# Bottom-MLP schedule: folding the closing pair of table passes into the MLP loops on ScalarE and TensorE

A Trainium2 kernel in raw Bass, reviewed for correctness before it was run.

## The reference

~~~python
import numpy as np
import jax
import jax.numpy as jnp
def _softmax(x, axis=-1):
    return jax.nn.softmax(x, axis=axis)
def _gelu(x):
    return jax.nn.gelu(x, approximate=True)
def _silu(x):
    return jax.nn.silu(x)
def _sigmoid(x):
    return jax.nn.sigmoid(x)
def _layernorm(x, axis=-1, eps=1e-05):
    m = jnp.mean(x, axis=axis, keepdims=True)
    v = jnp.var(x, axis=axis, keepdims=True)
    return (x - m) / jnp.sqrt(v + eps)
def _scatter_add(tgt, idx, src, axis=0):
    return tgt.at[idx].add(src)
def _segment_sum(src, seg, n):
    return jax.ops.segment_sum(src, seg, n)
kernel_name = 'mk_rec_standalone_d1_rec_r8_165e10'
def setup_inputs(seed: int=0):
    np.random.seed(seed)
    _w = jnp.asarray
    def _rec_inputs():
        import jax
        import jax.numpy as jnp
        _rk = jax.random.key(seed)
        r_dense_x = -0.00338568 + 1.0005 * jax.random.normal(jax.random.fold_in(_rk, 1), (2048, 13), jnp.float32)
        r_sparse_off = jax.random.randint(jax.random.fold_in(_rk, 2), (26, 2048), 0, 2048, jnp.int32)
        return (r_dense_x, r_sparse_off)
    r_dense_x, r_sparse_off = _rec_inputs()
    def _L0_rec_setup():
        import jax, jax.numpy as jnp
        import numpy as np
        NUM_SPARSE = 26
        EMB_ROWS = 12500
        D = 64
        B = 2048
        NUM_DENSE = 13
        NUM_FEA = NUM_SPARSE + 1
        def _emb_bag_sum(table, idx, off):
            seg = jnp.searchsorted(off, jnp.arange(idx.shape[0]), side='right') - 1
            return jax.ops.segment_sum(table[idx], seg, num_segments=off.shape[0])
        def _forward(dense_x, sparse_off, sparse_idx, emb_tables, W_bot0, b_bot0, W_bot1, b_bot1, W_bot2, b_bot2, W_top0, b_top0, W_top1, b_top1, W_top2, b_top2):
            x = jax.nn.relu(dense_x @ W_bot0 + b_bot0)
            x = jax.nn.relu(x @ W_bot1 + b_bot1)
            x = jax.nn.relu(x @ W_bot2 + b_bot2)
            pooled = jax.vmap(_emb_bag_sum)(emb_tables, sparse_idx, sparse_off)
            T = jnp.concatenate([x[:, None, :], jnp.transpose(pooled, (1, 0, 2))], axis=1)
            Z = jnp.einsum('bik,bjk->bij', T, T)
            li, lj = np.triu_indices(NUM_FEA, k=1)
            z = jnp.concatenate([x, Z[:, li, lj]], axis=1)
            y = jax.nn.relu(z @ W_top0 + b_top0)
            y = jax.nn.relu(y @ W_top1 + b_top1)
            y = y @ W_top2 + b_top2
            return jax.nn.sigmoid(y[:, 0])
        key = jax.random.key(seed)
        ks = jax.random.split(key, 12)
        inp = {}
        inp['dense_x'] = jax.random.normal(ks[0], (B, NUM_DENSE), dtype=jnp.float32)
        inp['sparse_off'] = jnp.tile(jnp.arange(B, dtype=jnp.int64)[None, :], (NUM_SPARSE, 1))
        inp['sparse_idx'] = jax.random.randint(ks[1], (NUM_SPARSE, B), 0, EMB_ROWS, dtype=jnp.int64)
        inp['emb_tables'] = jax.random.uniform(ks[2], (NUM_SPARSE, EMB_ROWS, D), dtype=jnp.float32, minval=-0.01, maxval=0.01)
        def lin(k, fan_in, fan_out):
            lim = (6.0 / (fan_in + fan_out)) ** 0.5
            return jax.random.uniform(k, (fan_in, fan_out), dtype=jnp.float32, minval=-lim, maxval=lim)
        inp['W_bot0'] = lin(ks[3], NUM_DENSE, 512)
        inp['b_bot0'] = jnp.zeros((512,), jnp.float32)
        inp['W_bot1'] = lin(ks[4], 512, 256)
        inp['b_bot1'] = jnp.zeros((256,), jnp.float32)
        inp['W_bot2'] = lin(ks[5], 256, D)
        inp['b_bot2'] = jnp.zeros((D,), jnp.float32)
        inter = NUM_FEA * (NUM_FEA - 1) // 2 + D
        inp['W_top0'] = lin(ks[6], inter, 512)
        inp['b_top0'] = jnp.zeros((512,), jnp.float32)
        inp['W_top1'] = lin(ks[7], 512, 256)
        inp['b_top1'] = jnp.zeros((256,), jnp.float32)
        inp['W_top2'] = lin(ks[8], 256, 1)
        inp['b_top2'] = jnp.zeros((1,), jnp.float32)
        return inp
    _L0_rec_all = _L0_rec_setup()
    _L0_rec_in = {k: v for k, v in _L0_rec_all.items() if k in ('sparse_idx', 'emb_tables', 'W_bot0', 'b_bot0', 'W_bot1', 'b_bot1', 'W_bot2', 'b_bot2', 'W_top0', 'b_top0', 'W_top1', 'b_top1', 'W_top2', 'b_top2')}
    del _L0_rec_all
    return {'r_dense_x': r_dense_x, 'r_sparse_off': r_sparse_off, 'L0_rec_sparse_idx': _L0_rec_in['sparse_idx'], 'L0_rec_emb_tables': _L0_rec_in['emb_tables'], 'L0_rec_W_bot0': _L0_rec_in['W_bot0'], 'L0_rec_b_bot0': _L0_rec_in['b_bot0'], 'L0_rec_W_bot1': _L0_rec_in['W_bot1'], 'L0_rec_b_bot1': _L0_rec_in['b_bot1'], 'L0_rec_W_bot2': _L0_rec_in['W_bot2'], 'L0_rec_b_bot2': _L0_rec_in['b_bot2'], 'L0_rec_W_top0': _L0_rec_in['W_top0'], 'L0_rec_b_top0': _L0_rec_in['b_top0'], 'L0_rec_W_top1': _L0_rec_in['W_top1'], 'L0_rec_b_top1': _L0_rec_in['b_top1'], 'L0_rec_W_top2': _L0_rec_in['W_top2'], 'L0_rec_b_top2': _L0_rec_in['b_top2']}
def reference(r_dense_x, r_sparse_off, L0_rec_sparse_idx, L0_rec_emb_tables, L0_rec_W_bot0, L0_rec_b_bot0, L0_rec_W_bot1, L0_rec_b_bot1, L0_rec_W_bot2, L0_rec_b_bot2, L0_rec_W_top0, L0_rec_b_top0, L0_rec_W_top1, L0_rec_b_top1, L0_rec_W_top2, L0_rec_b_top2):
    import jax
    import jax.numpy as jnp
    def _L0_rec_ref(dense_x, sparse_off, sparse_idx, emb_tables, W_bot0, b_bot0, W_bot1, b_bot1, W_bot2, b_bot2, W_top0, b_top0, W_top1, b_top1, W_top2, b_top2):
        import jax, jax.numpy as jnp
        import numpy as np
        NUM_SPARSE = 26
        EMB_ROWS = 12500
        D = 64
        B = 2048
        NUM_DENSE = 13
        NUM_FEA = NUM_SPARSE + 1
        def _emb_bag_sum(table, idx, off):
            seg = jnp.searchsorted(off, jnp.arange(idx.shape[0]), side='right') - 1
            return jax.ops.segment_sum(table[idx], seg, num_segments=off.shape[0])
        def _forward(dense_x, sparse_off, sparse_idx, emb_tables, W_bot0, b_bot0, W_bot1, b_bot1, W_bot2, b_bot2, W_top0, b_top0, W_top1, b_top1, W_top2, b_top2):
            x = jax.nn.relu(dense_x @ W_bot0 + b_bot0)
            x = jax.nn.relu(x @ W_bot1 + b_bot1)
            x = jax.nn.relu(x @ W_bot2 + b_bot2)
            pooled = jax.vmap(_emb_bag_sum)(emb_tables, sparse_idx, sparse_off)
            T = jnp.concatenate([x[:, None, :], jnp.transpose(pooled, (1, 0, 2))], axis=1)
            Z = jnp.einsum('bik,bjk->bij', T, T)
            li, lj = np.triu_indices(NUM_FEA, k=1)
            z = jnp.concatenate([x, Z[:, li, lj]], axis=1)
            y = jax.nn.relu(z @ W_top0 + b_top0)
            y = jax.nn.relu(y @ W_top1 + b_top1)
            y = y @ W_top2 + b_top2
            return jax.nn.sigmoid(y[:, 0])
        return _forward(dense_x, sparse_off, sparse_idx, emb_tables, W_bot0, b_bot0, W_bot1, b_bot1, W_bot2, b_bot2, W_top0, b_top0, W_top1, b_top1, W_top2, b_top2)
    y = _L0_rec_ref(r_dense_x, r_sparse_off, L0_rec_sparse_idx, L0_rec_emb_tables, L0_rec_W_bot0, L0_rec_b_bot0, L0_rec_W_bot1, L0_rec_b_bot1, L0_rec_W_bot2, L0_rec_b_bot2, L0_rec_W_top0, L0_rec_b_top0, L0_rec_W_top1, L0_rec_b_top1, L0_rec_W_top2, L0_rec_b_top2)
    return y
_drawn_inputs = setup_inputs
def setup_inputs(seed=0):
    import zlib
    import numpy as np
    out = dict(_drawn_inputs(seed))
    spreads = {'L0_rec_b_bot0': (0.0, 0.8),
     'L0_rec_b_bot1': (0.0, 0.8),
     'L0_rec_b_bot2': (0.0, 2.0),
     'L0_rec_b_top0': (0.0, 0.467),
     'L0_rec_b_top1': (0.0, 0.8)}
    factors = {'r_dense_x': 6.814,
     'L0_rec_emb_tables': 8.0,
     'L0_rec_W_bot0': 6.688,
     'L0_rec_W_bot1': 5.025,
     'L0_rec_W_bot2': 5.611,
     'L0_rec_W_top2': 3.123}
    for name, (base, spread) in spreads.items():
        noise = np.random.default_rng([zlib.crc32(name.encode()), seed]).standard_normal(out[name].shape)
        drawn = base * np.exp(spread * noise) if base else spread * noise
        out[name] = jnp.asarray(drawn.astype(out[name].dtype))
    for name, factor in factors.items():
        out[name] = (out[name] * factor).astype(out[name].dtype)
    return out
~~~

## The kernel before

This version passed the check below.

~~~python
from contextlib import ExitStack
import concourse.bass as bass
from concourse import mybir
F32 = mybir.dt.float32
BF16 = mybir.dt.bfloat16
F16 = mybir.dt.float16
I32 = mybir.dt.int32
ALU = mybir.AluOpType
ACT = mybir.ActivationFunctionType
AX = mybir.AxisListType
P = 128
T = 26
FEA = T + 1
ROWS = 12500
D = 64
B = 2048
NB = B // P
HALF = B // 2
STEPS = 2 * NB - 1
DENSE, H0, H1 = 13, 512, 256
Y0, Y1 = 512, 256
CH = 256
NCH = B // CH
HCH = CH // 2
QUAD = 4
FPAD = 32
PAD = FPAD - FEA
NJ = (T - PAD + QUAD - 1) // QUAD
SUB = 4
UNITS = HCH // (SUB * QUAD)
GB = 2 * SUB * QUAD
BANK = 512
BEATS = 8
ROWS_LEFT = NB + NB // 2 - 1
LAG = NB - 2
def build(nc, off, idx, tables, xT, Wb0, bb0, Wb1, bb1, Wb2, bb2, Wt0, bt0, Wt1, bt1, Wt2, bt2, out):
    with ExitStack() as ctx:
        def sb(name, shape, dt=F32):
            return ctx.enter_context(nc.sbuf_tensor(name, shape, dt))
        def sem(name):
            return ctx.enter_context(nc.semaphore(name))
        featT = sb("featT", [P, FEA * HALF])
        wt0 = sb("wt0", [P, NJ, Y0])
        z = sb("z", [P, 2, NJ, 2, HCH])
        x_sb = sb("x_sb", [DENSE, B])
        still = sb("still", [P, 2, GB, FPAD])
        moving = sb("moving", [P, 2, GB // QUAD, 2, QUAD, T])
        NR = NB * D
        loop = sb("loop", [P, 2 * NR + 16 * P + NR])
        ge_lo = sb("ge_lo", [P, NB, P], BF16)
        eq_hi = sb("eq_hi", [P, NB, NB], BF16)
        lt_hi = sb("lt_hi", [P, NB, NB], BF16)
        lo_all = sb("lo_all", [P, (T + 1) * NB], F16)
        hi_all = sb("hi_all", [P, (T + 1) * NB], F16)
        lo_slot = sb("lo_slot", [P, NB])
        idx_all = sb("idx_all", [P, (T + 2) * NB], I32)
        idx_slot = sb("idx_slot", [P, 2, NB], I32)
        seg = sb("seg", [P, 2, NB])
        k_row = sb("k_row", [1, T * 32], I32)
        ident = sb("ident", [P, P])
        iota_l = sb("iota_l", [P, P], BF16)
        ones = sb("ones", [P, P], BF16)
        zeros = sb("zeros", [P, P], BF16)
        iota_h = sb("iota_h", [P, NB])
        bag_base = sb("bag_base", [P, NB])
        wt2 = sb("wt2", [P, Y1 // P])
        bias = sb("bias", [P, 16])
        cb0, cb1, cb2, ct0, ct1, ct2 = 0, 4, 6, 7, 11, 13
        def parts(tile, *widths):
            at, found = 0, []
            for w in widths:
                found.append(tile[:, at:at + w])
                at += w
            return found
        rows, member, pooled = parts(loop, 2 * NR, 16 * P, NR)
        rows = rows.rearrange("p (a r) -> p a r", a=2)
        member = member.rearrange("p (s b) -> p s b", b=P)
        top0, top1, wt1, y_out = parts(loop, Y0 // P * CH, Y1 // P * CH, Y0 // P * Y1, 2 * CH)
        top0 = top0.rearrange("p (m c) -> p m c", c=CH)
        top1 = top1.rearrange("p (m c) -> p m c", c=CH)
        wt1 = wt1.rearrange("p (k n) -> p k n", n=Y1)
        early = z[:, :, :, :, :].rearrange("p s n h b -> p (s n h b)")
        wb0, wb1, wb2, hid0 = parts(early, H0, H0 // P * H1, H1 // P * D, H0 // P * CH)
        hid1 = still[:, :, :, :].rearrange("p s b f -> p (s b f)")[:, 0:H1 // P * CH]
        wb1 = wb1.rearrange("p (k n) -> p k n", n=H1)
        wb2 = wb2.rearrange("p (k n) -> p k n", n=D)
        hid0 = hid0.rearrange("p (m c) -> p m c", c=CH)
        hid1 = hid1.rearrange("p (m c) -> p m c", c=CH)
        wb0 = wb0[0:DENSE, :]
        late = featT[:, (FEA - 8) * HALF:]
        TN = T * NB
        PW = STEPS + LAG
        (thr_raw, thr_i, lo_i, hi_i, idx_raw, idx_base, passed, block_end, k_of_step, k_int, off0, thr) = parts(
            late, B, TN, TN, TN, TN, TN, (NB - 1) * PW, NB, 32, 32, 1, B + 1)
        thr_raw, thr_i, lo_i, hi_i, idx_raw, idx_base, k_int = (
            x.bitcast(I32) for x in (thr_raw, thr_i, lo_i, hi_i, idx_raw, idx_base, k_int))
        thr_raw, passed, k_of_step, k_int, off0, thr = (x[0:T, :] for x in (thr_raw, passed, k_of_step, k_int, off0, thr))
        ps = ctx.enter_context(nc.psum_tensor("ps", [P, 8 * BANK], F32))
        def bank(n, k=1):
            return ps[:, n * BANK:(n + k) * BANK]
        COUNTS = bank(3)[:, 0:NB]
        ACC = (0, 4)
        off_in, idx_in, w_in, x_in = sem("off_in"), sem("idx_in"), sem("w_in"), sem("x_in")
        top_in = sem("top_in")
        consts_ready = sem("consts_ready")
        pool_step = sem("pool_step")
        dve_step = sem("dve_step")
        idx_ready = sem("idx_ready")
        thr_ready = sem("thr_ready")
        thr_turned = sem("thr_turned")
        digit_ready = sem("digit_ready")
        hot_ready = sem("hot_ready")
        counts_ready = sem("counts_ready")
        seg_ready = sem("seg_ready")
        kint_ready = sem("kint_ready")
        krow_in = sem("krow_in")
        slot_ready = sem("slot_ready")
        rows_in = [[sem(f"rows_in_{par}{h}") for h in "ab"] for par in ("even_", "odd_")]
        member_ready = sem("member_ready")
        member_used = sem("member_used")
        acc_read = sem("acc_read")
        turned = sem("turned")
        turned_read = sem("turned_read")
        mlp_made = sem("mlp_made")
        mlp_read = sem("mlp_read")
        zeros_ready = sem("zeros_ready")
        staged = sem("staged")
        gram_made = sem("gram_made")
        gram_act = sem("gram_act")
        gram_dve = sem("gram_dve")
        spare_act = sem("spare_act")
        spare_dve = sem("spare_dve")
        x_placed = sem("x_placed")
        top_made = sem("top_made")
        top_read = sem("top_read")
        out_done = [sem("out_done_a"), sem("out_done_b")]
        pool_held, dve_held, pe_held = sem("pool_held"), sem("dve_held"), sem("pe_held")
        block = ctx.enter_context(nc.Block())
        def stair_registers(engine_type, t):
            _, ks = nc.values_load_multi_w_load_instructions(
                k_row[0:1, bass.ds(t * 32, STEPS)], engines=(engine_type,), min_val=0, max_val=NB - 1,
                skip_runtime_bounds_check_because="k is a count of at most 15 blocks")
            return [nc.s_assert_within(k, max(0, s - NB + 1), min(NB - 1, s),
                                       skip_runtime_bounds_check_because="the staircase stays within the blocks")
                    for s, k in enumerate(ks)]
        def beat_steps(u):
            return range(4 * u, min(4 * u + 4, STEPS))
        def each_chunk(engine, do):
            do(0, 0, True, False)
            with engine.Fori(0, NCH // 2 - 1) as i:
                do(2 * i + 1, 1, False, False)
                do(2 * i + 2, 0, False, False)
            do(NCH - 1, 1, False, True)
        def copy_unit(eng, copy, cs, spare, done, c, slot, u):
            unit, par, col = UNITS * c + u, u % 2, u * SUB * QUAD
            eng.wait_ge(gram_made, unit + 5)
            banks = ps[:, (4 + 2 * par) * BANK:(6 + 2 * par) * BANK].rearrange("p (g h j) -> p h g j", h=2, g=SUB)
            def z_of(bag):
                return z[:, slot, :, :, col + bag:col + SUB * QUAD:QUAD].rearrange("p n h g -> p h g n")
            for bag in cs:
                last = copy(z_of(bag)[0:FPAD], banks[32 * bag:32 * bag + 32, :, :, bag * T:bag * T + NJ])
            last.then_inc(spare, 1)
            for m in (1, 2, 3, 0):
                if m == 0:
                    eng.wait_ge(spare, unit + 1)
                r = FPAD if m else FEA
                n = len(range(1 + PAD + m, FEA, QUAD))
                for bag in cs:
                    first = bag * T + PAD + m
                    last = copy(z_of(bag)[32 * m:32 * m + r, :, :, 0:n],
                                banks[32 * bag:32 * bag + r, :, :, first:first + (n - 1) * QUAD + 1:QUAD])
            last.then_inc(done, 1)
        def bags_of(at, rows_of, first, end):
            return featT[rows_of, first * HALF:end * HALF].rearrange("p (f b) -> p b f", b=HALF)[
                :, bass.ds(at, GB)]
        def stage_still(copy, at, slot, first, end):
            copy(still[:, slot, :, first:end], bags_of(at, slice(0, P), first, end))
            if first == 0:
                copy(still[:, slot, :, FEA:], bags_of(at, slice(0, P), 0, PAD))
        def stage_moving(copy, at, slot, half, first, end):
            first = max(first, 1)
            rows_of = slice(D * half, D * half + D)
            return copy(moving[rows_of, slot, :, half, :, first - 1:end - 1],
                        bags_of(at, rows_of, first, end).rearrange("p (g b) f -> p g b f", b=QUAD))
        def gram_unit(c, u):
            pe, unit = nc.tensor, UNITS * c + u
            if u % 2 == 0:
                pe.wait_ge(staged, UNITS // 2 * c + (u // 2 + 1))
            pe.wait_ge(gram_act, unit + 1)
            pe.wait_ge(gram_dve, unit + 1)
            slot = u // 2 % 2
            for g in range(SUB):
                group = SUB * (u % 2) + g
                at = (4 + 2 * (u % 2)) * BANK + 2 * P * g
                last = pe.matmul(ps[:, at:at + 2 * P].rearrange("p (h j) -> p h j", h=2)[:, :, 0:QUAD * T],
                                 still[:, slot, QUAD * group:QUAD * (group + 1)].rearrange("p b f -> p (b f)"),
                                 moving[:, slot, group].rearrange("p h b f -> p h (b f)"), start=True, stop=True)
            last.then_inc(gram_made, 1)
        MLP_FROM = T // 2 - 1 - NCH
        MLP_TILES = (0, 1, 2, 3), (4, 5, 6)
        @block.sync
        def _(sp):
            sp.dma_start(idx_raw, idx).then_inc(idx_in, 16)
            sp.dma_start(thr_raw, off).then_inc(off_in, 16)
            sp.dma_start(x_sb[:, :], xT).then_inc(x_in, 16)
            sp.dma_start(wb0, Wb0).then_inc(x_in, 16)
            sp.dma_start(wb1, Wb1.rearrange("(k p) n -> p k n", p=P)).then_inc(x_in, 16)
            sp.dma_start(wb2, Wb2.rearrange("(k p) n -> p k n", p=P)).then_inc(x_in, 16)
            for col, vec, n, w in ((cb0, bb0, H0, P), (cb1, bb1, H1, P), (cb2, bb2, D, D),
                                   (ct0, bt0, Y0, P), (ct1, bt1, Y1, P), (ct2, bt2, 1, 1)):
                sp.dma_start(bias[0:w, col:col + n // w], vec).then_inc(w_in, 16)
            sp.dma_start(wt2[:, :], Wt2).then_inc(w_in, 16)
            sp.dma_start(wt0[:, :, :], Wt0).then_inc(w_in, 16)
            sp.wait_ge(kint_ready, 1)
            sp.dma_start(k_row[0:1, :].rearrange("a (t s) -> a t s", t=T), k_int).then_inc(krow_in, 16)
            sp.wait_ge(turned_read, T + 2)
            sp.dma_start(wt1, Wt1.rearrange("(k p) n -> p k n", p=P)).then_inc(top_in, 16)
            answer = out.rearrange("a (h c b) -> a c h b", h=2, c=NCH)
            for c in range(NCH):
                sp.wait_ge(top_read, 7 * (c + 2))
                sp.dma_start(answer[:, c], y_out[0:1, (c % 2) * CH:(c % 2 + 1) * CH].rearrange(
                    "a (h b) -> a h b", h=2)).then_inc(out_done[c % 2], 16)
            for done in out_done:
                sp.wait_ge(done, 16 + 16 * NCH // 2)
        W_IN = 8 * 16
        @block.gpsimd
        def _(pool):
            g = nc.gpsimd
            small = dict(channel_multiplier=0, allow_small_or_imprecise_dtypes=True)
            g.iota(idx_base, [[ROWS, T], [0, NB]], base=0, channel_multiplier=0).then_inc(consts_ready, 1)
            g.memset(ident[:, :], 0.0).then_inc(pool_step, 1)
            pool.wait_ge(pool_step, 1)
            g.affine_select(out=ident[:, :], in_=ident[:, :], compare_op=ALU.not_equal, fill=1.0, base=0,
                            pattern=[[-1, P]], channel_multiplier=1).then_inc(consts_ready, 1)
            g.iota(block_end, [[P, NB]], base=P, **small).then_inc(consts_ready, 1)
            g.iota(iota_l[:, :], [[1, P]], base=0, **small).then_inc(consts_ready, 1)
            g.iota(iota_h[:, :], [[1, NB]], base=0, **small).then_inc(consts_ready, 1)
            g.iota(bag_base[:, :], [[P, NB]], base=0, **small).then_inc(consts_ready, 1)
            g.memset(ones[:, :], 1.0).then_inc(consts_ready, 1)
            g.memset(zeros[:, :], 0.0).then_inc(consts_ready, 1)
            table_rows = tables.rearrange("t r d -> (t r) d")
            with pool.Fori(0, T // 2) as it:
                for par in range(2):
                    for h in range(2):
                        pool.wait_ge(slot_ready, 4 * it + 2 * par + h + 1)
                        pool.sem_inc(pool_held, 1)
                        for k in range(h * NB // 2, (h + 1) * NB // 2):
                            g.indirect_dma_start(
                                rows[:, par, k * D:(k + 1) * D], None, table_rows,
                                bass.IndirectOffsetOnAxis(ap=idx_slot[:, par, k:k + 1], axis=0),
                            ).then_inc(rows_in[par][h], 16)
            g.memset(moving[0:D, :, :, 1], 0.0).then_inc(pool_step, 1)
            g.memset(moving[D:P, :, :, 0], 0.0).then_inc(pool_step, 1)
            pool.wait_ge(pool_step, 3)
            pool.wait_ge(turned_read, T + 1)
            g.memset(z[32:D, :, NJ - 1], 0.0).then_inc(zeros_ready, 1)
        CONSTS = 8
        @block.vector
        def _(dve):
            v = nc.vector
            chain = [0]
            def link(ins):
                chain[0] += 1
                ins.then_inc(dve_step, 1)
                dve.wait_ge(dve_step, chain[0])
            dve.wait_ge(idx_in, 16)
            dve.wait_ge(consts_ready, 1)
            v.memset(idx_all[:, TN:], 0)
            v.tensor_tensor(idx_all[:, 0:TN], idx_raw, idx_base, ALU.add).then_inc(idx_ready, 1)
            v.memset(pooled, 0.0).then_inc(acc_read, 1)
            dve.wait_ge(off_in, 16)
            v.memset(lo_all[:, TN:], 0.0)
            v.memset(hi_all[:, TN:], 0.0)
            v.memset(thr[:, 0:1], 0.0)
            v.memset(thr[:, B:B + 1], float(B))
            v.tensor_copy(off0, thr_raw[:, 0:1])
            link(v.tensor_copy(thr[:, 1:B], thr_raw[:, 1:B]))
            s = B // 2
            while s:
                n = B // (2 * s)
                mid = thr[:, s:s + (n - 1) * 2 * s + 1:2 * s]
                left = thr[:, 0:(n - 1) * 2 * s + 1:2 * s]
                right = thr[:, 2 * s:2 * s + (n - 1) * 2 * s + 1:2 * s]
                link(v.tensor_tensor(mid, mid, left, ALU.max))
                link(v.tensor_tensor(mid, mid, right, ALU.min))
                s //= 2
            link(v.tensor_scalar(off0, off0, 0.0, None, ALU.max))
            v.tensor_tensor(thr[:, 0:1], off0, thr[:, 1:2], ALU.min).then_inc(thr_ready, 1)
            dve.wait_ge(consts_ready, CONSTS)
            table = passed.rearrange("p (k j) -> p k j", k=NB - 1)
            v.memset(table[:, :, 0:LAG + 1], 0.0)
            v.memset(table[:, :, LAG + NB:], 1.0)
            starts = thr[:, P:B:P].rearrange("p (k j) -> p k j", k=1).broadcast_to([T, NB - 1, NB - 1])
            ends = block_end[0:T, 0:NB - 1].rearrange("p (k j) -> p k j", j=1).broadcast_to([T, NB - 1, NB - 1])
            link(v.tensor_tensor(table[:, :, LAG + 1:LAG + NB], starts, ends, ALU.is_ge))
            diagonal = passed[:, LAG:LAG + (NB - 1) * (PW - 1)].rearrange("p (k s) -> p s k", k=NB - 1)
            v.memset(k_int, 0)
            link(v.tensor_reduce(k_of_step[:, 0:STEPS], diagonal[:, 0:STEPS, :], AX.X, ALU.add))
            v.tensor_copy(k_int[:, 0:STEPS], k_of_step[:, 0:STEPS]).then_inc(kint_ready, 1)
            dve.wait_ge(thr_turned, 1)
            link(v.tensor_copy(thr_i.rearrange("p (t c) -> p c t", t=T),
                               bank(0)[:, 0:TN].rearrange("p (c t) -> p c t", t=T)))
            link(v.tensor_scalar(lo_i, thr_i, P - 1, None, ALU.bitwise_and))
            link(v.tensor_scalar(hi_i, thr_i, 7, None, ALU.arith_shift_right))
            link(v.tensor_copy(lo_all[:, 0:TN], lo_i))
            link(v.tensor_copy(hi_all[:, 0:TN], hi_i))
            def digits(t):
                hi = hi_all[:, bass.ds(t * NB, NB)].rearrange("p (c h) -> p c h", h=1).broadcast_to([P, NB, NB])
                io = iota_h[:, :].rearrange("p (c h) -> p c h", c=1).broadcast_to([P, NB, NB])
                v.tensor_tensor(eq_hi[:, :, :], hi, io, ALU.is_equal)
                v.tensor_tensor(lt_hi[:, :, :], hi, io, ALU.is_lt)
                v.tensor_copy(lo_slot[:, :], lo_all[:, bass.ds(t * NB, NB)]).then_inc(digit_ready, 1)
                dve.wait_ge(digit_ready, t + 1)
                dve.sem_inc(dve_held, 1)
            def low_digit(c):
                return v.tensor_scalar(ge_lo[:, c, :], iota_l[:, :], lo_slot[:, c:c + 1], None, ALU.is_ge)
            def find_seg(par, t):
                dve.wait_ge(counts_ready, t + 1)
                v.tensor_scalar(seg[:, par, :], COUNTS, -1.0, None, ALU.add).then_inc(seg_ready, 1)
            digits(0)
            for c in range(NB):
                last = low_digit(c)
            last.then_inc(hot_ready, 1)
            find_seg(0, 0)
            def table_sums(par, t):
                ks = stair_registers(mybir.EngineType.DVE, t)
                dve.wait_ge(seg_ready, t + 1)
                dve.sem_inc(dve_held, 1)
                for u in range(BEATS):
                    s1 = beat_steps(u)[-1]
                    seen = STEPS * t + STEPS + (s1 - 16) + 1 if s1 >= 16 else STEPS * t + min(s1 + 16, STEPS - 1) + 1
                    dve.wait_ge(member_used, seen)
                    dve.sem_inc(dve_held, 1)
                    for s in beat_steps(u):
                        last = v.tensor_scalar(member[:, s % 16, :], iota_l[:, :], bag_base[:, bass.ds(ks[s] * -1 + s, 1)],
                                               seg[:, par, bass.ds(ks[s], 1)], ALU.add, ALU.is_equal)
                    last.then_inc(member_ready, 1)
                    if u == 0:
                        digits(t + 1)
                    for c in range(4 * u, min(4 * u + 4, NB)):
                        last = low_digit(c)
                    if u == 3:
                        last.then_inc(hot_ready, 1)
                find_seg(1 - par, t + 1)
            dve.wait_ge(krow_in, 16)
            with dve.Fori(0, T // 2) as it:
                for par in range(2):
                    table_sums(par, 2 * it + par)
            def stage(at, slot, first=0, end=FEA):
                stage_still(v.tensor_copy, at, slot, first, end)
                for half in range(2):
                    last = stage_moving(v.tensor_copy, at, slot, half, first, end)
                if end == FEA:
                    last.then_inc(staged, 1)
            dve.wait_ge(turned_read, T + 1)
            for batch in range(2):
                stage(GB * batch, batch, 0, T)
            dve.wait_ge(turned_read, T + 2)
            for batch in range(2):
                stage(GB * batch, batch, T)
            def chunk(c, slot, first, last):
                if not first:
                    dve.wait_ge(top_made, 7 * c - 3)
                for u in range(UNITS):
                    if u % 2 == 0 and not (first and u == 0) and not (last and u == UNITS - 2):
                        dve.wait_ge(gram_made, UNITS * c + u + 4)
                        stage(HCH * c + GB * (u // 2 + 1), (u // 2 + 1) % 2)
                    copy_unit(dve, v.tensor_copy, (3,), spare_dve, gram_dve, c, slot, u)
            each_chunk(dve, chunk)
        @block.scalar
        def _(act):
            a = nc.scalar
            def hand_indices(par, t, h):
                w = NB // 2
                a.copy(idx_slot[:, par, h * w:(h + 1) * w],
                       idx_all[:, bass.ds(t * NB + h * w, w)]).then_inc(slot_ready, 1)
            def mlp_tile(c, half, i):
                act.wait_ge(mlp_made, 7 * c + 7 * NCH // 2 * half + i + 1)
                src = bank(6 + i % 2)[:, 0:CH]
                if i < 4:
                    a.activation(hid0[:, i, :], src, ACT.Relu, bias=bias[:, cb0 + i:cb0 + i + 1]).then_inc(mlp_read, 1)
                elif i < 6:
                    a.activation(hid1[:, i - 4, :], src, ACT.Relu,
                                 bias=bias[:, cb1 + i - 4:cb1 + i - 3]).then_inc(mlp_read, 1)
                else:
                    a.activation(featT[D * half:D * half + D, bass.ds(c * CH, CH)], src[0:D, :],
                                 ACT.Relu, bias=bias[0:D, cb2:cb2 + 1]).then_inc(mlp_read, 1)
            def copy_turned(par, t):
                act.wait_ge(turned, t + 1)
                a.copy(featT[:, bass.ds(t * HALF, HALF)], bank(ACC[par], 2)).then_inc(turned_read, 1)
            def table(par, t, tile=None):
                tiles = MLP_TILES[par] if tile else ()
                for i in tiles[:1]:
                    tile(i)
                copy_turned(1 - par, t)
                for i in tiles[1:3]:
                    tile(i)
                act.wait_ge(member_used, t * STEPS + STEPS + ROWS_LEFT)
                hand_indices(par, t + 2, 0)
                for i in tiles[3:]:
                    tile(i)
                act.wait_ge(member_used, t * STEPS + 2 * STEPS)
                hand_indices(par, t + 2, 1)
                a.copy(pooled.rearrange("p (j h d) -> p h j d", h=2, d=D),
                       bank(ACC[par], 2).rearrange("p (h j d) -> p h j d", h=2, d=D)).then_inc(acc_read, 1)
            act.wait_ge(idx_ready, 1)
            for par in range(2):
                for h in range(2):
                    hand_indices(par, par, h)
            act.wait_ge(w_in, W_IN)
            act.wait_ge(thr_turned, 1)
            with act.Fori(0, MLP_FROM) as it:
                for par in range(2):
                    table(par, 2 * it + par)
            for half in range(2):
                with act.Fori(0, NCH // 2) as c:
                    for par in range(2):
                        table(par, 2 * c + (2 * MLP_FROM + NCH * half + par), lambda i: mlp_tile(c, half, i))
            for par in range(2):
                table(par, T - 2 + par)
            copy_turned(1, T)
            def top_tile(c, slot, i):
                act.wait_ge(top_made, 7 * c + i + 8)
                if i < 4:
                    a.activation(top0[:, i, :], bank(i)[:, 0:CH], ACT.Relu,
                                 bias=bias[:, ct0 + i:ct0 + i + 1]).then_inc(top_read, 1)
                elif i < 6:
                    a.activation(top1[:, i - 4, :], bank(i - 4)[:, 0:CH], ACT.Relu,
                                 bias=bias[:, ct1 + i - 4:ct1 + i - 3]).then_inc(top_read, 1)
                else:
                    act.wait_ge(out_done[slot], 8 * c + (16 - 8 * slot))
                    a.activation(y_out[0:1, slot * CH:(slot + 1) * CH], bank(2)[0:1, 0:CH], ACT.Sigmoid,
                                 bias=bias[0:1, ct2:ct2 + 1]).then_inc(top_read, 1)
            def chunk(c, slot, first, last):
                if not first:
                    act.wait_ge(top_made, 7 * c - 3)
                for u in range(UNITS):
                    copy_unit(act, a.copy, (0, 1, 2), spare_act, gram_act, c, slot, u)
                    if u == UNITS - 2:
                        for half in range(2):
                            x = a.copy(z[D:P, slot, NJ - 1, half, :],
                                       featT[D * half:D * half + D, bass.ds(c * HCH, HCH)])
                        x.then_inc(x_placed, 1)
                    if u and not first:
                        top_tile(c - 1, 1 - slot, u - 1)
            each_chunk(act, chunk)
            for i in range(7):
                top_tile(NCH - 1, 1, i)
        @block.tensor
        def _(pe):
            mm = nc.tensor.matmul
            pe.sem_inc(member_used, STEPS)
            pe.sem_inc(turned_read, 1)
            pe.sem_inc(mlp_read, 1)
            pe.sem_inc(gram_made, 4)
            pe.sem_inc(gram_act, 2)
            pe.sem_inc(gram_dve, 2)
            pe.sem_inc(top_made, 7)
            pe.sem_inc(top_read, 7)
            pe.sem_inc(out_done[0], 16)
            pe.sem_inc(out_done[1], 16)
            pe.wait_ge(consts_ready, CONSTS)
            pe.wait_ge(thr_ready, 1)
            for c in range(NB):
                last = nc.tensor.transpose(bank(0)[:, c * T:(c + 1) * T], thr[:, c * P:(c + 1) * P], ident[0:T, 0:T])
            last.then_inc(thr_turned, 1)
            def count(t):
                pe.wait_ge(hot_ready, t + 1)
                for c in range(NB):
                    mm(COUNTS, ones[:, :], lt_hi[:, c, :], start=(c == 0), stop=False)
                for c in range(NB):
                    last = mm(COUNTS, ge_lo[:, c, :], eq_hi[:, c, :], start=False, stop=(c == NB - 1))
                last.then_inc(counts_ready, 1)
            count(0)
            def top_tile(c, slot, i):
                zc = z[:, slot].rearrange("p n h b -> p n (h b)")
                if i == 0:
                    pe.wait_ge(x_placed, c + 1)
                    pe.wait_ge(gram_act, UNITS * c + (UNITS + 2))
                    pe.wait_ge(gram_dve, UNITS * c + (UNITS + 2))
                if i < 4:
                    pe.wait_ge(top_read, 7 * c + (5, 6, 7, 4)[i])
                    dst = bank(i)[:, 0:CH]
                    pairs = [(wt0[:, n, i * P:(i + 1) * P], zc[:, n]) for n in range(NJ)]
                else:
                    pe.wait_ge(top_read, 7 * c + (11, 11, 13)[i - 4])
                    if i < 6:
                        dst = bank(i - 4)[:, 0:CH]
                        pairs = [(wt1[:, k, (i - 4) * P:(i - 3) * P], top0[:, k, :]) for k in range(Y0 // P)]
                    else:
                        dst = bank(2)[0:1, 0:CH]
                        pairs = [(wt2[:, k:k + 1], top1[:, k, :]) for k in range(Y1 // P)]
                for k, (weights, columns) in enumerate(pairs):
                    last = mm(dst, weights, columns, start=(k == 0), stop=(k == len(pairs) - 1))
                last.then_inc(top_made, 1)
            def mlp_tile(c, half, i):
                n7 = 7 * c + 7 * NCH // 2 * half
                pe.wait_ge(mlp_read, n7 + (1, 1, 2, 3, 5, 5, 7)[i])
                if i < 4:
                    pe.sem_inc(pe_held, 1)
                dst = bank(6 + i % 2)[:, 0:CH]
                if i < 4:
                    mm(dst, wb0[:, i * P:(i + 1) * P], x_sb[:, bass.ds(half * HALF + c * CH, CH)],
                       start=True, stop=True).then_inc(mlp_made, 1)
                elif i < 6:
                    for k in range(H0 // P):
                        last = mm(dst, wb1[:, k, (i - 4) * P:(i - 3) * P], hid0[:, k, :],
                                  start=(k == 0), stop=(k == H0 // P - 1))
                    last.then_inc(mlp_made, 1)
                else:
                    for k in range(H1 // P):
                        last = mm(dst[0:D, :], wb2[:, k, :], hid1[:, k, :], start=(k == 0), stop=(k == H1 // P - 1))
                    last.then_inc(mlp_made, 1)
            def turn(par, t):
                pe.wait_ge(acc_read, t + 1)
                for j in range(NB // 2):
                    last = nc.tensor.transpose(bank(ACC[par], 2)[:, j * P:(j + 1) * P],
                                               pooled[:, j * P:(j + 1) * P], ident[:, :])
                last.then_inc(turned, 1)
            def table(par, it, t, tile=None):
                ks = stair_registers(mybir.EngineType.PE, t)
                acc = ACC[par]
                pe.wait_ge(turned_read, t + 1)
                for h in range(2):
                    mm(bank(acc + h)[:, 0:D], zeros[:, :], zeros[:, 0:D], start=True, stop=False, skip_group_check=True)
                pe.wait_ge(rows_in[par][0], 128 * it + 128)
                for u in range(BEATS):
                    if u == 2:
                        turn(1 - par, t)
                        pe.wait_ge(rows_in[par][1], 128 * it + 128)
                    pe.wait_ge(member_ready, t * BEATS + u + 1)
                    for s in beat_steps(u):
                        mm(ps[:, bass.ds(ks[s] * -D + (s * D + acc * BANK), D)], member[:, s % 16, :],
                           rows[:, par, bass.ds(ks[s] * D, D)], start=False, stop=(s == STEPS - 1),
                           skip_group_check=True).then_inc(member_used, 1)
                    if u == 5:
                        count(t + 1)
                    if tile and u % 2 == 0 and u // 2 < len(MLP_TILES[par]):
                        tile(MLP_TILES[par][u // 2])
            pe.wait_ge(krow_in, 16)
            pe.wait_ge(x_in, 64)
            pe.wait_ge(w_in, W_IN)
            with pe.Fori(0, MLP_FROM) as it:
                for par in range(2):
                    table(par, it, 2 * it + par)
            for half in range(2):
                it0 = MLP_FROM + NCH // 2 * half
                with pe.Fori(0, NCH // 2) as c:
                    for par in range(2):
                        table(par, c + it0, 2 * c + (2 * it0 + par), lambda i: mlp_tile(c, half, i))
            for par in range(2):
                table(par, T // 2 - 1, T - 2 + par)
            turn(1, T)
            pe.wait_ge(zeros_ready, 1)
            def chunk(c, slot, first, last):
                for u in range(UNITS):
                    gram_unit(c, u)
                    if u and not first:
                        top_tile(c - 1, 1 - slot, u - 1)
                if first:
                    pe.wait_ge(top_in, 16)
            each_chunk(pe, chunk)
            for i in range(7):
                top_tile(NCH - 1, 1, i)
_INS = ["off", "idx", "tables", "xT", "Wb0", "bb0", "Wb1", "bb1", "Wb2", "bb2", "Wt0", "bt0", "Wt1", "bt1", "Wt2", "bt2"]
def kernel(r_dense_x, r_sparse_off, L0_rec_sparse_idx, L0_rec_emb_tables, L0_rec_W_bot0, L0_rec_b_bot0,
           L0_rec_W_bot1, L0_rec_b_bot1, L0_rec_W_bot2, L0_rec_b_bot2, L0_rec_W_top0, L0_rec_b_top0,
           L0_rec_W_top1, L0_rec_b_top1, L0_rec_W_top2, L0_rec_b_top2):
    import numpy as np
    import concourse.bacc as bacc
    from concourse.bass_utils import run_bass_kernel_spmd as run
    def column(vec, w):
        return np.ascontiguousarray(np.asarray(vec).reshape(-1, w).T)
    w0 = np.asarray(L0_rec_W_top0)
    wt0 = np.zeros((P, NJ, Y0), w0.dtype)
    row = D
    for i in range(FEA):
        for j in range(i + 1, FEA):
            n, m = divmod(j - 1 - PAD, QUAD)
            at = (32 * m + i, n) if j > PAD else (FEA + i, j - 1)
            wt0[at] = w0[row]
            row += 1
    wt0[D:P, NJ - 1] = w0[0:D]
    data = {
        "off": np.asarray(r_sparse_off),
        "idx": np.ascontiguousarray(np.asarray(L0_rec_sparse_idx).reshape(T, NB, P).transpose(2, 0, 1).reshape(P, T * NB)),
        "tables": np.asarray(L0_rec_emb_tables),
        "xT": np.ascontiguousarray(np.asarray(r_dense_x).T),
        "Wb0": np.asarray(L0_rec_W_bot0), "bb0": column(L0_rec_b_bot0, P),
        "Wb1": np.asarray(L0_rec_W_bot1), "bb1": column(L0_rec_b_bot1, P),
        "Wb2": np.asarray(L0_rec_W_bot2), "bb2": column(L0_rec_b_bot2, D),
        "Wt0": wt0, "bt0": column(L0_rec_b_top0, P),
        "Wt1": np.asarray(L0_rec_W_top1), "bt1": column(L0_rec_b_top1, P),
        "Wt2": column(L0_rec_W_top2, P), "bt2": column(L0_rec_b_top2, 1),
    }
    nc = bacc.Bacc("TRN2", target_bir_lowering=False, num_devices=1)
    args = [nc.dram_tensor(n, data[n].shape, mybir.dt.from_np(data[n].dtype), kind="ExternalInput").ap() for n in _INS]
    out = nc.dram_tensor("out", (1, B), F32, kind="ExternalOutput").ap()
    build(nc, *args, out)
    result = run(nc, [data], core_ids=[0])
    return result.results[0]["out"].reshape(B)
~~~

## The change

The bottom MLP runs inside the embedding-table loop, one 256-column chunk per pair of tables. The change starts the MLP one pair later, with `MLP_FROM = T // 2 - NCH`, so that its eight chunks ride on the last eight pairs. The separately unrolled final pair on ScalarE and TensorE then goes away, which shortens the program while every table is still visited once.

~~~diff
--- before.py
+++ after.py
@@ -195,9 +195,9 @@
                 last = pe.matmul(ps[:, at:at + 2 * P].rearrange("p (h j) -> p h j", h=2)[:, :, 0:QUAD * T],
                                  still[:, slot, QUAD * group:QUAD * (group + 1)].rearrange("p b f -> p (b f)"),
                                  moving[:, slot, group].rearrange("p h b f -> p h (b f)"), start=True, stop=True)
             last.then_inc(gram_made, 1)
-        MLP_FROM = T // 2 - 1 - NCH
+        MLP_FROM = T // 2 - NCH
         MLP_TILES = (0, 1, 2, 3), (4, 5, 6)
         @block.sync
         def _(sp):
             sp.dma_start(idx_raw, idx).then_inc(idx_in, 16)
@@ -415,10 +415,8 @@
             for half in range(2):
                 with act.Fori(0, NCH // 2) as c:
                     for par in range(2):
                         table(par, 2 * c + (2 * MLP_FROM + NCH * half + par), lambda i: mlp_tile(c, half, i))
-            for par in range(2):
-                table(par, T - 2 + par)
             copy_turned(1, T)
             def top_tile(c, slot, i):
                 act.wait_ge(top_made, 7 * c + i + 8)
                 if i < 4:
@@ -547,10 +545,8 @@
                 it0 = MLP_FROM + NCH // 2 * half
                 with pe.Fori(0, NCH // 2) as c:
                     for par in range(2):
                         table(par, c + it0, 2 * c + (2 * it0 + par), lambda i: mlp_tile(c, half, i))
-            for par in range(2):
-                table(par, T // 2 - 1, T - 2 + par)
             turn(1, T)
             pe.wait_ge(zeros_ready, 1)
             def chunk(c, slot, first, last):
                 for u in range(UNITS):
~~~

## The check

The check is the build for the chip, then a run in the instruction-level simulator with its race detector on. The run must end, and the outputs must be finite and agree with the reference within bounds. The ways it can end:

A. it passes
B. a data race: two accesses to the same memory (SBUF, PSUM or DRAM) that nothing orders, a PSUM bank conflict among them
C. a semaphore race: a wait that different increments can meet, or an increment or clear that is not ordered with a wait and can change what the wait sees
D. deadlock or hang: instructions wait on each other for ever, whether the build finds the cycle, the simulator stops, or the run times out
E. NaN or inf turns up in an output or on the way
F. wrong values: finite, but they differ from the reference by more than the check allows
G. a read of memory that was never written or still holds another tile's data, or an access out of bounds
H. the build refuses the kernel: no space, an operand or instruction that the hardware rules do not allow, or a check of the builder such as low-precision accumulation
I. the chip stops the program with an error

## The review, before the run

**Trip counts.** `MLP_FROM` goes from 4 to 5. The plain loop covers pairs 0–4 and the two MLP loops cover 5–8 and 9–12, which makes 13 pairs and 26 tables, as VectorE and GpSimd still run. On PE, `it0` is 5 and then 9, so `c + it0` ends at 12 and `t` at 25. ACT's `2 * c + (2 * MLP_FROM + NCH * half + par)` also ends at 25. `hand_indices` reaches t+2 = 27, inside `idx_all`. The MLP counts depend on `c` and `half` only and are unchanged. No wait loses its increment, so a deadlock is unlikely.

**What moved.** The last MLP chunk (half 1, c 3) used to run at t = 22, 23. It now runs at t = 24, 25, so tiles 4, 5 and 6 fall in table 25. The MLP's weights and hidden layers are borrowed memory: `early` is `z`, and `hid1` is `still`. Everything released by `turned_read >= T + 1` must be checked again. That count is PE's initial 1 plus 26 calls of `copy_turned`, so it is reached by `copy_turned(0, 25)`. In ACT's `table` this call comes after tile 4 but before tiles 5 and 6.

**`still` / `hid1`.** VectorE writes `still` after `dve.wait_ge(turned_read, T + 1)`, which alone would be too early. However, `find_seg(0, 26)` first waits for `counts_ready` 27. PE issues `count(26)` at u == 5, after tile 6 at u == 4, and tile 6 itself waited for ACT's tile 5. The hidden-layer write and read are therefore finished. Safe.

**`featT` feature 0.** The early `stage` calls read columns 0–63. The last tile 6 writes columns 768–1023. Later stages wait for T + 2, which ACT posts after tile 6. Safe.

**PSUM.** Bank 6 is read by ACT's tile 6 before `copy_turned(1, T)`. The Gram matmuls wait on `staged`, which follows T + 2. Safe.

**`z` / `wb1`: the place to trust least.** GpSimd runs `pool.wait_ge(turned_read, T + 1)` and then `g.memset(z[32:D, :, NJ - 1], 0.0)`.
- With NJ = 6, slot 0 of that memset covers flat columns 5·256 = 1280 to 1535 on partitions 32–63.
- In `early`, `wb0` takes 0–511, `wb1` 512–1535, `wb2` 1536–1663 and `hid0` 1664–2687. The memset therefore covers `wb1[32:64, 3, :]`.
- Slot 1 covers 2816–3071, which is unused.

PE's tile 5 reads `wb1[:, k, (i - 4) * P:(i - 3) * P]` for k = 0..3. At k = 3 that is columns 1408–1535 on all partitions, which the memset overlaps.

In table 25, PE at u == 2 issues `turn(0, 25)`, then waits for rows and members, runs four member matmuls, and only then runs tile 5. ACT's `copy_turned` needs only `turned`, which the turn already posted. ACT raises `turned_read` to 27 without waiting for PE's tile 5, and that releases GpSimd.

GpSimd has nothing else holding it. Its last `slot_ready` wait is 52, met at t = 23 (4 + 2·24), and `pool_step` is its own. PE's tile 5 waits only on `mlp_read` n7 + 5 (tile 3 read). PE takes `zeros_ready` only after the whole table loop. So the GpSimd write and the PE read of the same bytes have no order in either direction. The Trainium skill's architecture page says engines run in parallel and meet only through semaphores.

Before the change, PE's tile 5 of t = 23 reached GpSimd through `mlp_made`, ACT's program order and the later `copy_turned`. The removed pair provided that gap.

If the memset wins, the final 256 rows of x lose 32 weight rows for half of H1, giving finite wrong values. The race detector should report the missing order whichever side wins.

**Other.** Shapes, dtypes and instruction forms are unchanged, so the build should accept the kernel. Nothing new is read unwritten, and no new NaN source appears.

Chances: A 3%, B 91%, C 1%, D 1%, E 0.5%, F 2.5%, G 0.5%, H 0.3%, I 0.2%.

Forecast: B.

## The result

The version failed with a data race.

~~~text
RaceCondition: Single-core race (core 0)
WRITE(z) without proper synchronization with prior op READ(z) which is PE instruction #2005, but this WRITE is only synchronized with PE instructions through #1997.
Prior Instruction I-6539 :  PE Matmult out=[dt.float32@ps_set+3584:[[4096, 128], [1, 256]]] in=[dt.float32@z_set+2432:[[3072, 128], [1, 256]], dt.float32@z_set+1408:[[3072, 128], [1, 128]]] start_tensor_calc=False stop_tensor_calc=True tile_size=(128, 128) tile_position=(0, 0)  update:S[mlp_made]++1
Current Instruction I-227 :  PL Memset wait:S[turned_read]>=27 out=[dt.float32@z_set+99584:[[3072, 32], [1536, 2], [1, 256]]] mode=Const constant=0  update:S[zeros_ready]++1
~~~

## The repair

A later version passed the same check. Against the failing version:

~~~diff
--- before.py
+++ after.py
@@ -252,7 +252,7 @@
             g.memset(moving[0:D, :, :, 1], 0.0).then_inc(pool_step, 1)
             g.memset(moving[D:P, :, :, 0], 0.0).then_inc(pool_step, 1)
             pool.wait_ge(pool_step, 3)
-            pool.wait_ge(turned_read, T + 1)
+            pool.wait_ge(mlp_read, 7 * NCH + 1)
             g.memset(z[32:D, :, NJ - 1], 0.0).then_inc(zeros_ready, 1)
         CONSTS = 8
         @block.vector
@@ -352,6 +352,7 @@
                     last = stage_moving(v.tensor_copy, at, slot, half, first, end)
                 if end == FEA:
                     last.then_inc(staged, 1)
+            dve.wait_ge(mlp_read, 7 * NCH + 1)
             dve.wait_ge(turned_read, T + 1)
             for batch in range(2):
                 stage(GB * batch, batch, 0, T)
~~~

## Which parts matter

Each of these was run through the same check:

- only the part of the repair at lines 255 to 255 (from `pool.wait_ge(turned_read, T + 1)`) of the failing version: passed the check
- only the part of the repair at lines 355 to 355 (from `dve.wait_ge(turned_read, T + 1)`) of the failing version: failed with a data race, as before

## Why

**The fault.** `MLP_FROM = T // 2 - NCH` together with the removal of the closing pair puts the last MLP chunk (half 1, c 3) on tables 24 and 25. Tiles 4, 5 and 6 of that chunk run in table 25. The line left unadapted is GpSimd's `pool.wait_ge(turned_read, T + 1)` before `g.memset(z[32:D, :, NJ - 1], 0.0)`. The MLP weights live in `z` through `early`, so the memset must come after the last read of them.

**When the wait opens.** PE gives `turned_read` 1 at the start, and each `copy_turned` adds 1. The value 27 is reached by `copy_turned(0, 25)`. In ACT's `table` for par 1, that call stands after tile 4 and before tiles 5 and 6. Its own wait is for `turned` 26, which PE's `turn(0, 25)` posts at u == 2, before PE's own tile 5 in the same beat. GpSimd's remaining waits do not depend on tile 5 either.

**The message, decoded.**
- The write is at `z_set+99584` = 32·3072 + 1280, that is partition 32, column 1280, over 32 partitions, waiting on `S[turned_read]>=27`.
- In `early`, `wb0` takes columns 0–511 and `wb1` starts at 512, so `wb1[:, 3, :]` is 1280–1535.
- The read at `z_set+1408` is 1280 + 128, the k = 3, i = 5 weights. `z_set+2432` is 1664 + 3·256, which is `hid0[:, 3, :]`. The output at `ps_set+3584` is bank 7, which is `bank(6 + i % 2)` for i = 5.
- The detector names #2005 as the read and #1997 as the last ordered PE instruction. After the last transpose of `turn(0, 25)`, PE issues four member matmuls and the four matmuls of tile 5. That makes eight, which fits if only those are counted.

Tile 4 also reads this block but is ordered: ACT waits for its `mlp_made` before `copy_turned`. In the earlier version the last tile 5 ran in table 23, and ACT had consumed it before `copy_turned(0, 25)`.

**The repair.** `pool.wait_ge(mlp_read, 7 * NCH + 1)` waits for 57: PE's initial 1 plus 7·8 tiles. The last increment is ACT's tile 6 activation. ACT had waited for `mlp_made` from PE's tile 6, and that tile follows tile 5 in PE's program order. Every MLP read of `z` has therefore ended, as has every ACT write of `hid0`. Dropping the `turned_read` wait loses nothing, because ACT reaches that last tile 6 after `copy_turned(0, 25)`. This line alone passed, and it creates the missing order instead of hiding the report.

The VectorE line `dve.wait_ge(mlp_read, 7 * NCH + 1)` does not cure the race; alone it failed as before. The check does not need it. `still`, where `hid1` lives, is already protected: `find_seg(0, 26)` waits for `counts_ready` 27, which `count(26)` posts at u == 5, after PE's tile 6 at u == 4. The line states that order directly, and it also waits for ACT's tile 6 activation.

**Not settled.** The report names the matmul's read as the prior operation; it does not show whether the memset would land first on a chip, or whether any output value changed. What the extra VectorE wait costs in time is not shown.

## On a chip

Yes, it could do harm: the Trainium skill's architecture overview says that engines run in parallel, synchronise only through semaphores, and that unsynchronised access to the same memory is a real hazard. By the code, if the memset lands first, 32 rows of `wb1` are zeroed for half of H1, which can give finite wrong results for the last 256 bags. How often that would happen on a chip was not run.

## The review in hindsight

The review was right in letter and place. The deciding step was to list what moved onto table 25 and recheck every borrower of `z` and `still` released by `turned_read >= T + 1`. It then worked the flat columns out: the memset at 1280–1535 against tile 5's k = 3 read at 1408–1535, which agree with the memset and weight addresses the tool printed.

It also noted that in ACT's `table` the `copy_turned` call "comes after tile 4 but before tiles 5 and 6". That shows why tile 4 was ordered and tile 5 was not.

Its separate clearing of `still` through `counts_ready` 27 is supported by the runs of parts, since the repair without the VectorE line passed.

## What to carry to other kernels

When work is moved to a later loop trip, recheck every wait that marks the end of borrowed memory, because a count that once came well after the last use may now fall in the middle of it. Prefer to gate reuse on the semaphore that counts the uses themselves, or a step that waits for each of them, as `mlp_read` does here, over one that counts another stage that happened to run later. Work out the aliased column ranges and the position of the releasing increment within the trip, not only which trip it is in.
